# A change to a kernel

A Trainium2 kernel in raw Bass. Each change is traced through the code before it is run; then its result is given, and at the end why.

## The inputs

From the reference program:

~~~python
kernel_name = 'mk_seq_postln_d1_jaxref_r4_c802eb'
_drawn_inputs = setup_inputs
def setup_inputs(seed: int=0):
    np.random.seed(seed)
    _w = jnp.asarray
    def _L0_attn_setup():
        import jax, jax.numpy as jnp
        import numpy as np
        import math
        D_MODEL = 512
        NUM_HEADS = 16
        HEAD_DIM = D_MODEL // NUM_HEADS
        key = jax.random.key(seed)
        k_x, k_wqkv, k_bqkv, k_wo, k_bo = jax.random.split(key, 5)
        B, S = (2, 512)
        scale = 1.0 / math.sqrt(D_MODEL)
        return {'x': jax.random.normal(k_x, (B, S, D_MODEL), dtype=jnp.float32), 'w_qkv': jax.random.normal(k_wqkv, (3 * D_MODEL, D_MODEL), dtype=jnp.float32) * scale, 'b_qkv': jax.random.normal(k_bqkv, (3 * D_MODEL,), dtype=jnp.float32) * 0.01, 'w_out': jax.random.normal(k_wo, (D_MODEL, D_MODEL), dtype=jnp.float32) * scale, 'b_out': jax.random.normal(k_bo, (D_MODEL,), dtype=jnp.float32) * 0.01}
    _L0_attn_in = _L0_attn_setup()
    def _L0_ffn_setup():
        import jax, jax.numpy as jnp
        import numpy as np
        @jax.custom_vjp
        def ste_sign(x):
            return jnp.sign(x)
        def _ste_fwd(x):
            return (jnp.sign(x), None)
        def _ste_bwd(_, g):
            return (g,)
        ste_sign.defvjp(_ste_fwd, _ste_bwd)
        D_MODEL = 512
        D_HIDDEN = 2048
        key = jax.random.key(seed)
        k_x, k_up, k_dn = jax.random.split(key, 3)
        x = jax.random.normal(k_x, (2, 512, D_MODEL), dtype=jnp.float32)
        up_weight = jax.random.normal(k_up, (D_HIDDEN, D_MODEL), dtype=jnp.float32) * 0.02
        down_weight = jax.random.normal(k_dn, (D_MODEL, D_HIDDEN), dtype=jnp.float32) * 0.02
        up_scale = jnp.ones((D_HIDDEN,), dtype=jnp.float32)
        down_scale = jnp.ones((D_MODEL,), dtype=jnp.float32)
        output_scale = jnp.ones((1,), dtype=jnp.float32)
        return {'x': x, 'up_weight': up_weight, 'down_weight': down_weight, 'up_scale': up_scale, 'down_scale': down_scale, 'output_scale': output_scale}
    _L0_ffn_in = _L0_ffn_setup()
    _d = {'L0_attn_x': _L0_attn_in['x'], 'L0_attn_w_qkv': _L0_attn_in['w_qkv'], 'L0_attn_b_qkv': _L0_attn_in['b_qkv'], 'L0_attn_w_out': _L0_attn_in['w_out'], 'L0_attn_b_out': _L0_attn_in['b_out'], 'L0_ffn_up_weight': _L0_ffn_in['up_weight'], 'L0_ffn_down_weight': _L0_ffn_in['down_weight'], 'L0_ffn_up_scale': _L0_ffn_in['up_scale'], 'L0_ffn_down_scale': _L0_ffn_in['down_scale'], 'L0_ffn_output_scale': _L0_ffn_in['output_scale']}
    _x0 = _d['L0_attn_x']
    _d['L0_attn_x'] = jax.random.normal(jax.random.fold_in(jax.random.key(seed), 1), (2, 1024, 512), dtype=_x0.dtype)
    del _x0
    return _d
def setup_inputs(seed=0):
    import zlib
    import numpy as np
    out = dict(_drawn_inputs(seed))
    spreads = {'L0_ffn_up_scale': (1.0, 0.2), 'L0_ffn_down_scale': (1.0, 0.2)}
    factors = {'L0_attn_b_qkv': 6.112, 'L0_attn_b_out': 6.961}
    for name, (base, spread) in spreads.items():
        noise = np.random.default_rng([zlib.crc32(name.encode()), seed]).standard_normal(out[name].shape)
        drawn = base * np.exp(spread * noise) if base else spread * noise
        out[name] = jnp.asarray(drawn.astype(out[name].dtype))
    for name, factor in factors.items():
        out[name] = (out[name] * factor).astype(out[name].dtype)
    return out
~~~

## The kernel

This version passes the check below. Parts that the changes do not touch are left out, as marked.

~~~python
import numpy as np
import concourse.bass as bass
from concourse import mybir
from contextlib import ExitStack
FP32 = mybir.dt.float32
FP32R = mybir.dt.float32r
BF16 = mybir.dt.bfloat16
ALU = mybir.AluOpType
ACT = mybir.ActivationFunctionType
AXIS_X = mybir.AxisListType.X
P = 128
BATCH, SEQ, D, HEADS, FF = 2, 1024, 512, 16, 2048
HD = D // HEADS
TOKENS = BATCH * SEQ
DC = D // P
GROUPS = D // P
GH = P // HD
HALF = 512
QT = SEQ // P
STEPS = BATCH * GROUPS
SCALE = float(HD) ** -0.5
NEG = -3.0e38
EPS = 1e-5
PIECES = [(f, j, h) for f in range(2) for j in range(4 * (f + 1)) for h in range(GH)]
NP = len(PIECES)
RING = 14
DIAG = [n for n, (f, j, h) in enumerate(PIECES) if j >= 4 * f]
ND = len(DIAG)
PAIRED = [13, 13, 19.6, 19.6, 28, 28, 36, 36, 44, 44, 52, 52]
PAIRED_NORM = [19.7, 19.71, 19.72, 19.73, 52.05, 52.06, 52.07, 52.08]
ALONE = [10, 12.4, 15, 17.5, 24, 28, 31.5, 35, 38.5, 42.5, 46, 48.6]
ALONE_NORM = [17.6, 17.61, 17.62, 17.63, 48.7, 48.71, 48.72, 48.73]
MAXIMA = ([0.5, 1.2, 2.1, 2.6, 3.1, 3.6, 10.2, 10.9, 11.6, 12.3, 13.4, 14.3, 15.2, 16.1, 17, 17.9, 18.6, 19.2,
           24.2, 24.9, 25.6, 26.3, 27, 27.6] + [28.5 + 0.8 * u for u in range(24)])
BLOCK = [(4.2, 0.72), (13.3, 1.25), (28.3, 0.62), (36.3, 0.66)]
EVICT = [13.05, 28.05, 36.05, 44.05]
KEEP = [15.8, 31, 39, 47]
FILL = [18.5, 34, 48.2, 50]
UNITS = [(h, i, c) for f in range(2) for h in range(GH) for i in range(4 * f, 4 * f + 4) for c in range(f + 1)]
NU = len(UNITS)
NU0 = 4 * GH
NU1 = 24
NB = 4
PROJ = [(0, 0), (1, 0), (0, 1), (1, 1)]
PARTS = [(0, 0), (1, 0), (0, 1)]
VT = TOKENS // P
VSTAGE = 3
NJOBS = 18
CH = TOKENS // HALF
TT = HALF // P
HM = FF // P
FIRST_UP = NP * STEPS + 0.5
def wait(eng, sem, value):
    if value > 0:
        eng.wait_ge(sem, value)
def piece_cols(n):
    f, j, _ = PIECES[n]
    lo = max(HALF * f, P * j)
    return lo, HALF * (f + 1) - lo, lo - HALF * f
def plan():
    todo = []
    def put(slot, what, s=0, n=0):
        todo.append((slot, len(todo), (what, s, n)))
# ... lines 64 to 74 left out
            put(-190 + 10 * k, "stack", 0, k - 1)
        if k == 1:
            for c in range(DC):
                put(-179, "wv", 0, c)
    put(-155, "stack", 0, NB - 1)
    for n in range(8):
        put(-155, "x", 1, n)
    put(-155, "ones", 0)
    lone = 4
    for j in range(VT):
        for q in range(4):
            at = -150 + 4 * j + q
            put(at, "v", j, q)
            if j >= lone:
                u = 4 * (j - lone) + q
                put(at, "max", 0, u)
                if u == NU1 - 1:
                    put(at, "shift", 0, 0)
        put(at, "vout", j)
    for k, at in enumerate((-114, -106, -90, -86)):
        for m in range(12):
            put(at + 0.3 * m, "proj", 1, 12 * k + m)
        put(at + 5, "full", 1, k)
        put(at + 5, "high", 1, k)
        put(at + 6.5, "keep", 1, k)
        put((-104.5, -97, -81.5, -77)[k], "stack", 1, k)
    put(-104, "v_rows", 0)
    put(-1, "ones", 1)
    put(0.9, "row_max", 0, 1)
    put(1.2, "shift", 0, 1)
    for s in range(STEPS):
        t = NP * s
# ... lines 107 to 109 left out
        for g, at in enumerate(PAIRED if paired else ALONE):
            put(t + at, "pv", s, g)
            put(t + at, "sum", s, g)
        for q, at in enumerate(PAIRED_NORM if paired else ALONE_NORM):
            put(t + at, "norm", s, q)
        if s + 1 < STEPS:
            for u, at in enumerate(MAXIMA):
                put(t + at, "max", s + 1, u)
            put(t + 27.9, "shift", s + 1, 0)
            put(t + 47.2, "row_max", s + 1, 1)
            put(t + 48.2, "shift", s + 1, 1)
            put(t + 17, "v_rows", s + 1)
        if s + 2 < STEPS:
            for k, (at, each) in enumerate(BLOCK):
                for m in range(12):
                    put(t + at + each * m, "proj", s + 2, 12 * k + m)
                put(t + EVICT[k], "full", s + 2, k)
                put(t + EVICT[k] + 0.05, "high", s + 2, k)
                put(t + KEEP[k], "keep", s + 2, k)
                put(t + FILL[k], "stack", s + 2, k)
    for g in range(1, GROUPS):
        at = -81 if g == 1 else NP * (2 * g - 3) + 44.5
        put(at, "w_high", g)
        for c in range(DC):
            put(at, "w_low", g, c)
    late = NP * (STEPS - 2)
    put(late + 16, "consts")
    for k in range(NJOBS):
        put(late + (4 * k - 1.5 if k > 1 else -0.2), "job", 0, k)
        put(late + 4 * k + 6, "sign", 0, k)
    last = NP * (STEPS - 1)
    put(last + 1, "fetch", 0)
    put(last + 1, "fetch_x", 0)
    for i in range(4):
        put(last + 6 + i, "split", 0, i)
        put(last + 6 + 3 * i, "bias", 0, i)
        for m in range(12):
            put(last + 12 + 4 * i + 0.33 * m, "attn", 0, 12 * i + m)
        put(last + 16.2 + 4 * i, "y", 0, i)
        put(last + 31 + 1.5 * i, "norm1", 0, i)
        put(last + 34 + 2.5 * i, "turn", 0, i)
    put(last + 30, "std1", 0)
    for i in range(CH):
        t = FIRST_UP + 16 * i
        for m in range(HM):
            put(t + m, "up", i, m)
            if i < CH - 1 or m < HM - 2:
                put(t + m + 2.5, "down", i, m)
        if i == CH - 1:
            for q in range(TT):
                put(t + 17, "finish", i, q)
        for q in range(TT):
            put(t + 17.55, "z", i, q)
            put(t + 18.6 + q, "ln2", i, q)
            put(t + 19.5 + q, "out", i, q)
        if i + 1 < CH:
            put(t - 4 if i else t - 2, "fetch", i + 1)
            put(t + 0.5, "fetch_x", i + 1)
            for q in range(TT):
                put(t + 2.2 + 0.7 * q, "split", i + 1, q)
                put(t + 3 + q, "bias", i + 1, q)
                for m in range(12):
                    put(t + 5.2 + 2 * q, "attn", i + 1, 12 * q + m)
# ... lines 173 to 176 left out
def build(nc, x_rows, x_cols, w_qk, w_v, b_qk, b_v, w_out, b_out, up_w, down_w, up_s, down_s, out_s, out):
    top = ExitStack()
    with top:
        def sem(name):
            return top.enter_context(nc.semaphore(name))
        def sb(ctx, name, shape, dt, side=None):
            return ctx.enter_context(nc.sbuf_tensor(name, shape, dt, side=side))
        def pb(name):
            return top.enter_context(nc.psum_tensor(name, [P, HALF], FP32))
        heads_dram = nc.dram_tensor("heads_t", [GROUPS, P, TOKENS], FP32, kind="Internal").ap()
        qk_dram = nc.dram_tensor("qk_parts", [2, NB, P, 2, HALF], FP32, kind="Internal").ap()
        v_dram = nc.dram_tensor("v_all", [GROUPS, BATCH, P, QT, P], FP32, kind="Internal").ap()
# ... lines 189 to 194 left out
        s_wl = sem("w_low_ready")
# ... lines 196 to 202 left out
        s_vs = [sem(f"v_tile_stored{i}") for i in range(VSTAGE)]
        s_vl = [sem(f"v_rows_loaded{i}") for i in range(2)]
        s_proj = sem("projection_done")
        s_qk = sem("qk_high_ready")
        s_lo = sem("qk_low_ready")
# ... lines 208 to 217 left out
        s_score = sem("scores_ready")
# ... lines 219 to 225 left out
        s_sign = sem("late_weights_ready")
# ... lines 227 to 229 left out
        s_hl = sem("heads_loaded")
        s_hh = sem("heads_high_ready")
        s_hlo = sem("heads_low_ready")
# ... lines 233 to 235 left out
        s_y = sem("y_ready")
# ... lines 237 to 260 left out
        std1 = sb(top, "std1", [P, TT], FP32)
# ... lines 262 to 265 left out
        h1_even = sb(top, "h1_even", [P, TT, D], FP32)
# ... lines 267 to 276 left out
        stack = [stack0, stack1]
# ... lines 278 to 281 left out
        ones = sb(left, "ones", [P, HD], FP32)
# ... lines 283 to 294 left out
        late = top.enter_context(ExitStack())
        heads_raw = sb(late, "heads_raw", [P, DC, HALF], FP32)
        t_even = [sb(late, f"t_even_{n}", [P, DC, HALF], FP32R) for n in ("high", "low")]
        x_tile = sb(late, "x_tile", [P, TT, D], FP32)
        t_odd = [sb(late, f"t_odd_{n}", [P, DC, HALF], FP32R) for n in ("high", "low")]
        hid = [sb(late, f"hid_{n}", [P, 3, HALF], FP32R) for n in ("high", "low")]
# ... lines 301 to 304 left out
        turned = [t_even, t_odd]
        h1 = [h1_even, h1_odd]
        wo = [sb(late, f"w_out_{n}", [P, DC, D], FP32R, "right") for n in ("high", "low")]
# ... lines 308 to 314 left out
        ps_proj = pb("ps_proj")
        ps_unit = [pb(f"ps_unit{i}") for i in range(3)]
        ps_score = [pb(f"ps_score{i}") for i in range(2)]
        ps_heads = pb("ps_heads")
        ps_sum = pb("ps_sum")
        v_bank = [ps_heads, ps_sum, ps_score[1]]
        ps_turn = [ps_unit[0], ps_unit[2]]
        ps_attn, ps_turn2 = ps_unit[0], ps_unit[1]
        ps_up = [ps_proj, ps_unit[2]]
        ps_down = [ps_score[0], ps_score[1], ps_heads, ps_sum]
        def proj_bank(s, k):
            return ps_score[0] if s < 2 and (s + k) % 2 else ps_proj
        def score_bank(s, n):
            return (ps_score + [ps_proj, ps_unit[2]])[n % 4] if s == STEPS - 1 else ps_score[n % 2]
        def hidden_used(eng, steps):
            if steps > 0 and steps % HM:
                eng.wait_ge(s_dn, steps - steps // HM)
            elif steps > 0:
                eng.wait_ge(s_dt, TT * (steps // HM))
        def x_piece(b, n):
            f, c = n // DC, n % DC
            p = 8 * b + n
            return c, b * SEQ + f * HALF, p, probs[:, p % RING, :]
# ... lines 338 to 340 left out
        def _(sp):
            def load_x(b, n):
                c, t0, p, dst = x_piece(b, n)
                if p >= RING:
                    sp.wait_ge(s_xh, p - RING + 1)
                    sp.wait_ge(s_xl[0], p - RING + 1)
                sp.dma_start(dst, x_cols[c * P:(c + 1) * P, t0:t0 + HALF]).then_inc(s_x[p % RING], 16)
            def load_w(g):
                if g:
                    sp.wait_ge(s_wl, DC * g)
                sp.dma_start(w_raw[:, :, :, :], w_qk[g]).then_inc(s_wd, 16)
            load_w(0)
            sp.wait_ge(s_wd, 16)
            for n in range(4, 8):
                load_x(0, n)
            sp.dma_start(bias_sb[:, :, :], b_qk).then_inc(s_bias, 16)
            for n in range(4):
                sp.wait_ge(s_x[n], 16)
            sp.dma_start(wv_raw[:, :, :], w_v).then_inc(s_wvd, 16)
            for n in range(8):
                load_x(1, n)
            sp.dma_start(v_bias, b_v.partition_broadcast(P)).then_inc(s_bv, 16)
            load_w(1)
            for what, s, n in todo:
                if what == "v_rows":
                    for i in range(VSTAGE):
                        sp.wait_ge(s_vs[i], 16 * len([j for j in range(QT * (s % 2 + 1)) if j % VSTAGE == i]))
                    wait(sp, s_pv, NP * (s - 1))
                    sp.dma_start(v_rows[:, s % 2, :, :], v_dram[s // 2, s % 2]).then_inc(s_vl[s % 2], 16)
                if what == "w_low" and n == DC - 1 and 0 < s < GROUPS - 1:
                    load_w(s + 1)
                if what == "keep":
                    k = NB * s + n
                    sp.wait_ge(s_qk, k + 1)
                    sp.wait_ge(s_lo, k + 1)
                    wait(sp, s_stack[n], 48 * (s - 1))
                    sp.dma_start(qk_dram[s % 2, n], parts[:, k % 2, :, :].bitcast(FP32)).then_inc(s_keep[k % 2], 16)
                if what == "stack":
# ... lines 379 to 383 left out
                    if s == 1 and n > 1:
                        sp.wait_ge(s_vp, VT)
                    wait(sp, s_score, NP * (s - 2) + (16, 32, NP, NP)[n])
                    for quad, part in enumerate(((0, 0, 1), (0, 1, 0))[t]):
                        sp.dma_start(stack[s % 2][quad * HD:(quad + 1) * HD, 1 - t, f, :, :].bitcast(FP32),
# ... lines 389 to 406 left out
                if what == "job":
                    if n == 0:
                        sp.wait_ge(s_proj, NB * STEPS)
                    wait(sp, s_sign, n - 1)
                    if n in (2, 3):
                        sp.wait_ge(s_wol, n - 1)
# ... lines 413 to 415 left out
                        src = (up_w, down_w)[(n - 2) // 8][(n - 2) % 8 // 2, :, (n % 2) * 2 * HALF:(n % 2 + 1) * 2 * HALF]
                    sp.dma_start(raw[:, n % 2, :], src).then_inc(s_raw[n % 2], 16)
                if what == "fetch":
                    f, b = s % 2, s // 2
                    sp.wait_ge(s_st[f], 16 * (2 * (GROUPS - 1) + b + 1))
                    if s == 0:
                        sp.wait_ge(s_score, NP * (STEPS - 1))
                        sp.wait_ge(s_unit, NU * (STEPS - 1))
                    wait(sp, s_hh, DC * s)
                    wait(sp, s_hlo, DC * s)
                    sp.dma_start(heads_raw[:, :, :], heads_dram[:, :, s * HALF:(s + 1) * HALF]
                                 .rearrange("c p t -> p c t")).then_inc(s_hl, 16)
                if what == "fetch_x":
                    for i in range(TT):
                        wait(sp, s_h1, TT * (s - 1) + i + 1)
                        sp.dma_start(x_tile[:, i, :], x_rows[s * HALF + i * P:s * HALF + (i + 1) * P, :]).then_inc(s_xt[i], 16)
                if what == "out":
                    sp.wait_ge(s_o, TT * s + n + 1)
                    sp.dma_start(out[s * HALF + n * P:s * HALF + (n + 1) * P, :], out_sb[:, n % 2, :]).then_inc(s_os[n % 2], 16)
# ... lines 435 to 437 left out
        def _(pool):
            nc.gpsimd.memset(causal[:, :], 0.0).then_inc(s_const, 1)
            nc.gpsimd.memset(ident[:, :], 0.0).then_inc(s_const, 1)
            nc.gpsimd.memset(ones[:, :], 1.0).then_inc(s_const, 1)
            nc.gpsimd.memset(maxes[:, :, :], NEG).then_inc(s_const, 1)
            nc.gpsimd.memset(eps[:, :], EPS).then_inc(s_const, 1)
# ... lines 444 to 448 left out
            for what, s, n in todo:
                if what == "x" and s == 1:
                    c, t0, p, src = x_piece(1, n)
                    pool.wait_ge(s_xh, p + 1)
                    nc.gpsimd.tensor_tensor(xs[1][:, c, t0:t0 + HALF], src, xs[0][:, c, t0:t0 + HALF].bitcast(FP32),
                                            ALU.subtract).then_inc(s_xl[1], 1)
                if what == "w_low":
                    pool.wait_ge(s_wh, s + 1)
                    nc.gpsimd.tensor_tensor(ws[1][:, n, :, :], w_raw[:, n, :, :], ws[0][:, n, :, :].bitcast(FP32),
                                            ALU.subtract).then_inc(s_wl, 1)
                if what == "wv":
                    pool.wait_ge(s_wvh, n + 1)
                    nc.gpsimd.tensor_tensor(wv[1][:, n, :], wv_raw[:, n, :], wv[0][:, n, :].bitcast(FP32),
                                            ALU.subtract).then_inc(s_wvl, 1)
                if what == "ones":
                    pool.wait_ge(s_wl, DC * (s + 1))
                    pool.wait_ge(s_lo, NB * (s + 1))
                    pool.wait_ge(s_xl[1], 8)
                    pool.wait_ge(s_wvl, DC)
                    if s == 1:
                        pool.wait_ge(s_one, 1)
                        pool.wait_ge(s_vp, VT)
                    nc.gpsimd.memset(stack[s][96:98, 0, :, :].bitcast(FP32), 1.0).then_inc(s_one, 1)
                    pool.wait_ge(s_one, s + 1)
                if what == "high":
                    k = NB * s + n
                    pool.wait_ge(s_qk, k + 1)
                    nc.gpsimd.tensor_tensor(parts[:, k % 2, 1, :], qk_full[:, :], parts[:, k % 2, 0, :].bitcast(FP32),
                                            ALU.subtract).then_inc(s_lo, 1)
                if what == "score" and n in DIAG:
                    pool.wait_ge(s_exp, NP * s + n + 1)
                    tile = probs[:, (NP * s + n) % RING, 0:P]
                    nc.gpsimd.affine_select(out=tile, in_=tile, compare_op=ALU.is_ge, fill=0.0, base=0,
# ... lines 482 to 503 left out
        def _(act):
# ... lines 505 to 507 left out
            for what, s, n in todo:
# ... lines 509 to 547 left out
                if what == "sign":
                    act.wait_ge(s_raw[n % 2], 16 * (n // 2 + 1))
                    src = raw[:, n % 2, :]
                    if n < 2:
                        nc.scalar.activation(wo[0][:, 2 * n:2 * n + 2, :].rearrange("p c e -> p (c e)"), src,
                                             ACT.Copy).then_inc(s_sign, 1)
                    elif n < 10:
                        nc.scalar.activation(up_sb[:, 2 * (n - 2):2 * (n - 1), :, :].rearrange("p m c e -> p (m c e)"),
                                             src, ACT.Sign).then_inc(s_sign, 1)
                    else:
                        if n == 10:
                            for k in range(NB):
                                act.wait_ge(s_stack[k], 48 * STEPS)
                            act.wait_ge(s_lo, NB * STEPS)
                        nc.scalar.activation(down_sb[:, 2 * (n - 10):2 * (n - 9), :].rearrange("p m e -> p (m e)"),
                                             src, ACT.Sign).then_inc(s_sign, 1)
                if what == "split":
                    if n == 0:
                        act.wait_ge(s_hl, 16 * (s + 1))
                        wait(act, s_up, HM * (s - 1))
                        if s == 1:
                            act.wait_ge(s_score, NP * STEPS)
                    nc.scalar.activation(turned[s % 2][0][:, n, :], heads_raw[:, n, :], ACT.Copy).then_inc(s_hh, 1)
                if what == "std1":
                    act.wait_ge(s_mom, TT)
                    nc.scalar.activation(std1[:, :], mom1[:, :, 1], ACT.Sqrt, bias=eps[:, :]).then_inc(s_sq1, TT)
                if what == "ln1":
                    act.wait_ge(s_mom, TT * s + n + 1)
                    nc.scalar.activation(std1[:, n:n + 1], mom1[:, n, 1:2], ACT.Sqrt, bias=eps[:, :]).then_inc(s_sq1, 1)
                if what == "turn":
                    act.wait_ge(s_tt, TT * s + n + 1)
                    nc.scalar.activation(turned[s % 2][0][:, :, n * P:(n + 1) * P],
                                         ps_turn2[:, :].rearrange("p (c q) -> p c q", c=DC),
                                         ACT.Copy).then_inc(s_th, 1)
                if what == "up":
                    if s == 0 and n == 0:
                        act.wait_ge(s_c2, 64)
                        act.wait_ge(s_score, NP * STEPS)
                    act.wait_ge(s_up, HM * s + n + 1)
# ... lines 587 to 593 left out
        def _(dve):
# ... lines 595 to 598 left out
            for what, s, n in todo:
# ... lines 600 to 641 left out
                if what == "norm":
                    f, q = n // 4, n % 4
                    cols = slice(q * P, (q + 1) * P)
                    dve.wait_ge(s_pv, NP * s + (NP if f else 4 * GH))
                    if q == 0:
                        wait(dve, s_norm, QT * s + n)
                        wait(dve, s_st[1 - f], 16 * (s + f))
                    nc.vector.reciprocal(heads_sb[:, cols], ps_sum[:, cols]).then_inc(s_rc, 1)
                    dve.wait_ge(s_rc, QT * s + n + 1)
                    nc.vector.tensor_tensor(heads_sb[:, cols], ps_heads[:, cols], heads_sb[:, cols],
                                            ALU.mult).then_inc(s_norm, 1)
                if what == "split":
                    dve.wait_ge(s_hh, DC * s + n + 1)
                    nc.vector.tensor_tensor(turned[s % 2][1][:, n, :], heads_raw[:, n, :],
                                            turned[s % 2][0][:, n, :].bitcast(FP32), ALU.subtract).then_inc(s_hlo, 1)
                if what == "y":
                    if n == 0 and s == 1:
                        dve.wait_ge(s_pv, NP * STEPS)
                    dve.wait_ge(s_at, TT * s + n + 1)
                    dve.wait_ge(s_xb, TT * s + n + 1)
                    nc.vector.tensor_tensor(x_tile[:, n, :], ps_attn[:, :], x_tile[:, n, :], ALU.add).then_inc(s_y, 1)
                    dve.wait_ge(s_y, TT * s + n + 1)
                    nc.vector.bn_stats(stats[:, 0, :], x_tile[:, n, :]).then_inc(s_bn, 1)
                    bn += 1
                    dve.wait_ge(s_bn, bn)
                    wait(dve, s_rs, rs)
                    nc.vector.bn_aggr(mom1[:, n, :], stats[:, 0, :]).then_inc(s_mom, 1)
                if what == "std1":
                    dve.wait_ge(s_sq1, TT)
                    nc.vector.reciprocal(rstd1[:, :], std1[:, :]).then_inc(s_rs, 1)
                    rs += 1
                    dve.wait_ge(s_rs, rs)
                if what == "ln1":
                    dve.wait_ge(s_sq1, TT * s + n + 1)
                    nc.vector.reciprocal(rstd1[:, n:n + 1], std1[:, n:n + 1]).then_inc(s_rs, 1)
                    rs += 1
                    dve.wait_ge(s_rs, rs)
                if what in ("norm1", "ln1"):
                    if s == 0 and n == 0:
                        for i in range(VSTAGE):
                            dve.wait_ge(s_vs[i], 16 * len(range(i, VT, VSTAGE)))
                    wait(dve, s_zr, TT * (s - 1))
                    if s == 1 and n == 0:
                        dve.wait_ge(s_pv, NP * STEPS)
                    nc.vector.tensor_scalar(h1[s % 2][:, n, :], x_tile[:, n, :], mom1[:, n, 0:1], rstd1[:, n:n + 1],
                                            ALU.subtract, ALU.mult).then_inc(s_h1, 1)
                if what == "turn":
# ... lines 689 to 726 left out
        def _(pe):
            for what, s, n in todo:
                if what == "proj":
# ... lines 730 to 736 left out
                    if b == 0 and k == 0 and wp == 1:
                        pe.wait_ge(s_wl, DC * g + c + 1)
                    if s < 2 and t == 0 and m < DC:
                        pe.wait_ge(s_xh, 8 * b + DC * f + c + 1)
                    if s < 2 and t == 0 and xp == 1:
                        pe.wait_ge(s_xl[b], DC * f + c + 1)
                    if m == 0:
                        wait(pe, s_qk, NB * s + k - (s == 0 or s == 1 and k > 0))
                    mm = nc.tensor.matmul(proj_bank(s, k)[:, :], ws[wp][:, c, t, :], xs[xp][:, c, t0:t0 + HALF],
                                          start=(m == 0), stop=(m == 11))
                    if m == 11:
                        mm.then_inc(s_proj, 1)
                if what == "v":
                    j = s
# ... lines 751 to 765 left out
                    if n == 3:
                        mm.then_inc(s_vp, 1)
                if what == "max":
                    h, i, c = UNITS[n]
                    width = P * (i % 4 + 1) if c == i // 4 else HALF
                    f = i // 4
                    if n == 0 or n == NU0:
                        pe.wait_ge(s_stack[2 * f], 48 * (s + 1))
                        pe.wait_ge(s_stack[2 * f + 1], 48 * (s + 1))
                    if n == 2:
                        wait(pe, s_ml, 2 * s)
                    if n == NU1:
                        pe.wait_ge(s_ml, 2 * s + 1)
                    wait(pe, s_max, NU * s + n - 2)
                    nc.tensor.matmul(ps_unit[n % 3][:, 0:width], stack[s % 2][0:96, 1, f, h, i % 4 * P:(i % 4 + 1) * P],
                                     stack[s % 2][0:96, 0, c, h, 0:width], start=True, stop=True).then_inc(s_unit, 1)
                if what == "shift":
                    if s == 0 and n == 0:
                        pe.wait_ge(s_const, 7)
                    if n == 0:
                        pe.wait_ge(s_max, NU * s + NU1 - 2)
                    else:
                        pe.wait_ge(s_mc, s + 1)
                    nc.tensor.transpose(ps_turn[n][0:NU0, 0:P], row_max[:, :] if n else maxes[:, 0, 0:NU0],
                                        ident[:, :]).then_inc(s_mt, 1)
                if what == "score":
                    f, j, h = PIECES[n]
                    lo, width, _ = piece_cols(n)
                    off = P if width == P else 0
                    if n == 0:
                        pe.wait_ge(s_md[0], 32 * (s + 1))
                        if s < 2:
                            pe.wait_ge(s_one, s + 1)
                        if s == 0:
                            pe.wait_ge(s_qk, 2 * NB - 1)
                            pe.wait_ge(s_ve, VT)
                    if n == 4 * GH:
                        pe.wait_ge(s_md[1], 32 * (s + 1))
                    if s == STEPS - 1 and n == 2:
                        pe.wait_ge(s_qk, NB * STEPS)
                    if s == STEPS - 1 and n == 3:
                        pe.wait_ge(s_ml, 2 * STEPS)
                    if s < STEPS - 1 or n < 2:
                        wait(pe, s_exp, NP * s + n - 1)
                    elif n > 3:
                        pe.wait_ge(s_exp, NP * s + n - 3)
                    nc.tensor.matmul(score_bank(s, n)[:, 0:width + off],
                                     stack[s % 2][0:98, 0, j // 4, h, j % 4 * P:(j % 4 + 1) * P],
                                     stack[s % 2][0:98, 1, f, h, lo - off - HALF * f:lo + width - HALF * f],
                                     start=True, stop=True).then_inc(s_score, 1)
                if what in ("pv", "sum"):
# ... lines 817 to 822 left out
                    for h in range(GH):
# ... lines 824 to 832 left out
                        else:
                            pe.wait_ge(s_exp, NP * s + k + 1)
                        nc.tensor.matmul(ps_heads[rows, at:at + width], v_rows[:, s % 2, j, rows], tile, **args)
                if what == "attn":
                    i, m = n // 12, n % 12
                    (wp, xp), c = PARTS[m // DC], m % DC
                    if n == 0:
                        pe.wait_ge(s_hlo, DC * (s + 1))
                        if s == 0:
                            pe.wait_ge(s_ml, 2 * STEPS)
                            pe.wait_ge(s_sign, 2)
                            pe.wait_ge(s_wol, 2)
                    if m == 0:
                        wait(pe, s_y, TT * s + i)
                    mm = nc.tensor.matmul(ps_attn[:, :], turned[s % 2][xp][:, c, i * P:(i + 1) * P], wo[wp][:, c, :],
                                          start=(m == 0), stop=(m == 11))
                    if m == 11:
                        mm.then_inc(s_at, 1)
                if what == "turn":
                    pe.wait_ge(s_h1, TT * s + n + 1)
                    wait(pe, s_tl, TT * s + n)
                    if s == 0 and n == 0:
                        pe.wait_ge(s_max, NU * STEPS)
                    for c in range(DC):
                        mm = nc.tensor.transpose(ps_turn2[:, c * P:(c + 1) * P], h1[s % 2][:, n, c * P:(c + 1) * P],
                                                 ident[:, :])
                    mm.then_inc(s_tt, 1)
                if what == "up":
                    if n == 0:
                        pe.wait_ge(s_tl, TT * (s + 1))
                        if s == 0:
                            pe.wait_ge(s_sign, NJOBS)
                            pe.wait_ge(s_exp, NP * STEPS - 1)
                    if s == 0 and n == 1:
                        pe.wait_ge(s_exp, NP * STEPS)
                    wait(pe, s_hr, HM * s + n - 1)
                    for m in range(2 * DC):
                        mm = nc.tensor.matmul(ps_up[n % 2][:, :], up_sb[:, n, m % DC, :],
                                              turned[s % 2][m // DC][:, m % DC, :],
                                              start=(m == 0), stop=(m == 2 * DC - 1))
                    mm.then_inc(s_up, 1)
                if what == "down":
                    pe.wait_ge(s_hdl, HM * s + n + 1)
                    if s == 0 and n == 0:
                        pe.wait_ge(s_exp, NP * STEPS)
                    for i in range(TT):
                        if s == 0 and n == 0 and i == 2:
                            pe.wait_ge(s_norm, QT * STEPS)
                        if n == 0:
                            wait(pe, s_z, TT * (s - 1) + i + 1)
# ... lines 883 to 886 left out
                        if n == HM - 1 and i < TT - 1:
                            mm.then_inc(s_dt, 1)
                    if n == HM - 1:
                        mm.then_inc(s_dt, 1)
# ... lines 891 to 899 left out
def kernel(L0_attn_x, L0_attn_w_qkv, L0_attn_b_qkv, L0_attn_w_out, L0_attn_b_out, L0_ffn_up_weight,
# ... lines 901 to 923 left out
    args = [nc.dram_tensor(name, a.shape, FP32, kind="ExternalInput").ap() for name, a in arrays.items()]
    out = nc.dram_tensor("out", (TOKENS, D), FP32, kind="ExternalOutput").ap()
# ... lines 926 to 929 left out
~~~

## The check

Each version is built for the chip and then run in the instruction-level simulator with its race detector on. The run must end, and the outputs must be finite and agree with the reference within bounds. A version can fail by a data race, a semaphore race, a deadlock, NaN or inf, wrong values, a read of memory that it has not written, or a refusal by the build. The simulator fills memory that was never written with NaN and refuses most reads of bytes that still belong to an earlier tile. The race detector takes semaphore waits and drains, with what follows from them, as order. Queue order serves between TensorE's matmuls and transposes, except in the row-tile case below; on another engine it does not order a compute instruction's write after an earlier compute instruction's read, whatever the distance. It also counts as data races, when nothing orders them, two engines on one PSUM bank and 32-partition quadrant, reads included; two matmuls from different row tiles of one tiling mode into one bank and quadrant; and two Pool instructions in which different Q7 cores both read or both write the same 16 partitions, the cores being counted from each operand's start partition. A wait on an engine's compute instruction covers its earlier compute instructions. Most reads of SBUF or PSUM bytes last written under another tensor's name are refused, padding included.

## Change 1, to the kernel above

~~~diff
--- before.py
+++ after.py
@@ -30,16 +30,14 @@
 PAIRED_NORM = [19.7, 19.71, 19.72, 19.73, 52.05, 52.06, 52.07, 52.08]
 ALONE = [10, 12.4, 15, 17.5, 24, 28, 31.5, 35, 38.5, 42.5, 46, 48.6]
 ALONE_NORM = [17.6, 17.61, 17.62, 17.63, 48.7, 48.71, 48.72, 48.73]
-MAXIMA = ([0.5, 1.2, 2.1, 2.6, 3.1, 3.6, 10.2, 10.9, 11.6, 12.3, 13.4, 14.3, 15.2, 16.1, 17, 17.9, 18.6, 19.2,
-           24.2, 24.9, 25.6, 26.3, 27, 27.6] + [28.5 + 0.8 * u for u in range(24)])
-BLOCK = [(4.2, 0.72), (13.3, 1.25), (28.3, 0.62), (36.3, 0.66)]
-EVICT = [13.05, 28.05, 36.05, 44.05]
-KEEP = [15.8, 31, 39, 47]
-FILL = [18.5, 34, 48.2, 50]
-UNITS = [(h, i, c) for f in range(2) for h in range(GH) for i in range(4 * f, 4 * f + 4) for c in range(f + 1)]
+MAXIMA = ([10.2 + 0.55 * u for u in range(5)] + [13.4 + 0.55 * u for u in range(11)]
+          + [25.2 + 0.6 * u for u in range(5)] + [28.4 + 0.7 * u for u in range(27)])
+BLOCK = [(1, 2, 4.2, 0.72, 13.05, 15.8, 18.5), (1, 3, 13.3, 0.5, 19.65, 22.4, 24.8),
+         (2, 0, 22, 1.1, 36.05, 38.8, 41.3), (2, 1, 36.3, 0.6, 44.05, 46.8, 49.2)]
+UNITS = [(h, i, c) for f in range(2) for c in range(f + 1) for h in range(GH) for i in range(4 * f, 4 * f + 4)]
 NU = len(UNITS)
 NU0 = 4 * GH
-NU1 = 24
+NU1 = 33
 NB = 4
 PROJ = [(0, 0), (1, 0), (0, 1), (1, 1)]
 PARTS = [(0, 0), (1, 0), (0, 1)]
@@ -78,8 +76,10 @@
                 put(-179, "wv", 0, c)
     put(-155, "stack", 0, NB - 1)
     for n in range(8):
-        put(-155, "x", 1, n)
-    put(-155, "ones", 0)
+        put(-154, "load_x", 1, n)
+        put(-136 + 2 * n, "x", 1, n)
+    put(-153, "load_w", 1)
+    put(-119, "ones", 0)
     lone = 4
     for j in range(VT):
         for q in range(4):
@@ -91,13 +91,13 @@
                 if u == NU1 - 1:
                     put(at, "shift", 0, 0)
         put(at, "vout", j)
-    for k, at in enumerate((-114, -106, -90, -86)):
+    for k, at in enumerate((-114, -106)):
         for m in range(12):
             put(at + 0.3 * m, "proj", 1, 12 * k + m)
         put(at + 5, "full", 1, k)
         put(at + 5, "high", 1, k)
         put(at + 6.5, "keep", 1, k)
-        put((-104.5, -97, -81.5, -77)[k], "stack", 1, k)
+        put((-104.5, -97)[k], "stack", 1, k)
     put(-104, "v_rows", 0)
     put(-1, "ones", 1)
     put(0.9, "row_max", 0, 1)
@@ -115,40 +115,45 @@
         if s + 1 < STEPS:
             for u, at in enumerate(MAXIMA):
                 put(t + at, "max", s + 1, u)
-            put(t + 27.9, "shift", s + 1, 0)
+            put(t + 35.9, "shift", s + 1, 0)
             put(t + 47.2, "row_max", s + 1, 1)
-            put(t + 48.2, "shift", s + 1, 1)
+            put(t + (51.9 if s + 2 < STEPS else 48.2), "shift", s + 1, 1)
             put(t + 17, "v_rows", s + 1)
-        if s + 2 < STEPS:
-            for k, (at, each) in enumerate(BLOCK):
+        for ahead, k, at, each, evict, keep, fill in BLOCK:
+            if s + ahead < STEPS:
                 for m in range(12):
-                    put(t + at + each * m, "proj", s + 2, 12 * k + m)
-                put(t + EVICT[k], "full", s + 2, k)
-                put(t + EVICT[k] + 0.05, "high", s + 2, k)
-                put(t + KEEP[k], "keep", s + 2, k)
-                put(t + FILL[k], "stack", s + 2, k)
+                    put(t + at + each * m, "proj", s + ahead, 12 * k + m)
+                put(t + evict, "full", s + ahead, k)
+                put(t + evict + 0.05, "high", s + ahead, k)
+                put(t + keep, "keep", s + ahead, k)
+                put(t + fill, "stack", s + ahead, k)
     for g in range(1, GROUPS):
-        at = -81 if g == 1 else NP * (2 * g - 3) + 44.5
+        at = NP * (2 * g - 2) + 19.5
         put(at, "w_high", g)
         for c in range(DC):
             put(at, "w_low", g, c)
+        if g + 1 < GROUPS:
+            put(at + 6.5, "load_w", g + 1)
     late = NP * (STEPS - 2)
-    put(late + 16, "consts")
-    for k in range(NJOBS):
-        put(late + (4 * k - 1.5 if k > 1 else -0.2), "job", 0, k)
-        put(late + 4 * k + 6, "sign", 0, k)
+    put(late + 20, "consts")
+    signs = [late + 25, late + 28] + [late + 33 + 5 * k for k in range(8)] + [late + 88, late + 92]
+    signs += [FIRST_UP + 1 + 2 * k for k in range(6)]
+    for k, at in enumerate(signs):
+        put(late + 19.6 if k < 2 else signs[k - 2] + (3.5 if k < 4 else 0.5), "job", 0, k)
+        put(at, "sign", 0, k)
     last = NP * (STEPS - 1)
-    put(last + 1, "fetch", 0)
+    put(late + 30, "fetch", 0)
     put(last + 1, "fetch_x", 0)
+    put(last + 12, "fetch", 1)
     for i in range(4):
-        put(last + 6 + i, "split", 0, i)
+        put(last + 1.4 + i, "split", 0, i)
         put(last + 6 + 3 * i, "bias", 0, i)
         for m in range(12):
-            put(last + 12 + 4 * i + 0.33 * m, "attn", 0, 12 * i + m)
-        put(last + 16.2 + 4 * i, "y", 0, i)
-        put(last + 31 + 1.5 * i, "norm1", 0, i)
-        put(last + 34 + 2.5 * i, "turn", 0, i)
-    put(last + 30, "std1", 0)
+            put(last + 7 + 6 * i + 0.5 * m, "attn", 0, 12 * i + m)
+        put(last + 13.2 + 6 * i, "y", 0, i)
+        put(last + 33.4 + 1.2 * i, "norm1", 0, i)
+        put(last + 36 + 2.5 * i, "turn", 0, i)
+    put(last + 33, "std1", 0)
     for i in range(CH):
         t = FIRST_UP + 16 * i
         for m in range(HM):
@@ -163,7 +168,8 @@
             put(t + 18.6 + q, "ln2", i, q)
             put(t + 19.5 + q, "out", i, q)
         if i + 1 < CH:
-            put(t - 4 if i else t - 2, "fetch", i + 1)
+            if i:
+                put(t - 4, "fetch", i + 1)
             put(t + 0.5, "fetch_x", i + 1)
             for q in range(TT):
                 put(t + 2.2 + 0.7 * q, "split", i + 1, q)
@@ -319,11 +325,13 @@
         ps_sum = pb("ps_sum")
         v_bank = [ps_heads, ps_sum, ps_score[1]]
         ps_turn = [ps_unit[0], ps_unit[2]]
-        ps_attn, ps_turn2 = ps_unit[0], ps_unit[1]
+        ps_attn, ps_turn2 = [[ps_unit[0], ps_unit[1]], [ps_unit[0], ps_unit[0]]], ps_unit[1]
         ps_up = [ps_proj, ps_unit[2]]
         ps_down = [ps_score[0], ps_score[1], ps_heads, ps_sum]
         def proj_bank(s, k):
-            return ps_score[0] if s < 2 and (s + k) % 2 else ps_proj
+            return ps_score[0] if s == 0 and k % 2 or s == 1 and k == 0 else ps_proj
+        def heads_in(s):
+            return heads_raw if s else h1_even
         def score_bank(s, n):
             return (ps_score + [ps_proj, ps_unit[2]])[n % 4] if s == STEPS - 1 else ps_score[n % 2]
         def hidden_used(eng, steps):
@@ -357,18 +365,17 @@
             for n in range(4):
                 sp.wait_ge(s_x[n], 16)
             sp.dma_start(wv_raw[:, :, :], w_v).then_inc(s_wvd, 16)
-            for n in range(8):
-                load_x(1, n)
             sp.dma_start(v_bias, b_v.partition_broadcast(P)).then_inc(s_bv, 16)
-            load_w(1)
             for what, s, n in todo:
                 if what == "v_rows":
                     for i in range(VSTAGE):
                         sp.wait_ge(s_vs[i], 16 * len([j for j in range(QT * (s % 2 + 1)) if j % VSTAGE == i]))
                     wait(sp, s_pv, NP * (s - 1))
                     sp.dma_start(v_rows[:, s % 2, :, :], v_dram[s // 2, s % 2]).then_inc(s_vl[s % 2], 16)
-                if what == "w_low" and n == DC - 1 and 0 < s < GROUPS - 1:
-                    load_w(s + 1)
+                if what == "load_x":
+                    load_x(1, n)
+                if what == "load_w":
+                    load_w(s)
                 if what == "keep":
                     k = NB * s + n
                     sp.wait_ge(s_qk, k + 1)
@@ -419,13 +426,17 @@
                     f, b = s % 2, s // 2
                     sp.wait_ge(s_st[f], 16 * (2 * (GROUPS - 1) + b + 1))
                     if s == 0:
+                        for i in range(VSTAGE):
+                            sp.wait_ge(s_vs[i], 16 * len(range(i, VT, VSTAGE)))
+                    if s > 1:
+                        sp.wait_ge(s_hh, DC * s)
+                        sp.wait_ge(s_hlo, DC * s)
+                    sp.dma_start(heads_in(s)[:, :, :], heads_dram[:, :, s * HALF:(s + 1) * HALF]
+                                 .rearrange("c p t -> p c t")).then_inc(s_hl, 16)
+                if what == "fetch_x":
+                    if s == 0:
                         sp.wait_ge(s_score, NP * (STEPS - 1))
                         sp.wait_ge(s_unit, NU * (STEPS - 1))
-                    wait(sp, s_hh, DC * s)
-                    wait(sp, s_hlo, DC * s)
-                    sp.dma_start(heads_raw[:, :, :], heads_dram[:, :, s * HALF:(s + 1) * HALF]
-                                 .rearrange("c p t -> p c t")).then_inc(s_hl, 16)
-                if what == "fetch_x":
                     for i in range(TT):
                         wait(sp, s_h1, TT * (s - 1) + i + 1)
                         sp.dma_start(x_tile[:, i, :], x_rows[s * HALF + i * P:s * HALF + (i + 1) * P, :]).then_inc(s_xt[i], 16)
@@ -461,8 +472,8 @@
                     nc.gpsimd.tensor_tensor(wv[1][:, n, :], wv_raw[:, n, :], wv[0][:, n, :].bitcast(FP32),
                                             ALU.subtract).then_inc(s_wvl, 1)
                 if what == "ones":
-                    pool.wait_ge(s_wl, DC * (s + 1))
-                    pool.wait_ge(s_lo, NB * (s + 1))
+                    pool.wait_ge(s_wl, DC)
+                    pool.wait_ge(s_lo, NB + 2 * s)
                     pool.wait_ge(s_xl[1], 8)
                     pool.wait_ge(s_wvl, DC)
                     if s == 1:
@@ -565,9 +576,8 @@
                     if n == 0:
                         act.wait_ge(s_hl, 16 * (s + 1))
                         wait(act, s_up, HM * (s - 1))
-                        if s == 1:
-                            act.wait_ge(s_score, NP * STEPS)
-                    nc.scalar.activation(turned[s % 2][0][:, n, :], heads_raw[:, n, :], ACT.Copy).then_inc(s_hh, 1)
+                        act.wait_ge(s_score, NP * (STEPS - 1 + s) if s < 2 else NP * STEPS)
+                    nc.scalar.activation(turned[s % 2][0][:, n, :], heads_in(s)[:, n, :], ACT.Copy).then_inc(s_hh, 1)
                 if what == "std1":
                     act.wait_ge(s_mom, TT)
                     nc.scalar.activation(std1[:, :], mom1[:, :, 1], ACT.Sqrt, bias=eps[:, :]).then_inc(s_sq1, TT)
@@ -652,14 +662,14 @@
                                             ALU.mult).then_inc(s_norm, 1)
                 if what == "split":
                     dve.wait_ge(s_hh, DC * s + n + 1)
-                    nc.vector.tensor_tensor(turned[s % 2][1][:, n, :], heads_raw[:, n, :],
+                    nc.vector.tensor_tensor(turned[s % 2][1][:, n, :], heads_in(s)[:, n, :],
                                             turned[s % 2][0][:, n, :].bitcast(FP32), ALU.subtract).then_inc(s_hlo, 1)
                 if what == "y":
                     if n == 0 and s == 1:
                         dve.wait_ge(s_pv, NP * STEPS)
                     dve.wait_ge(s_at, TT * s + n + 1)
                     dve.wait_ge(s_xb, TT * s + n + 1)
-                    nc.vector.tensor_tensor(x_tile[:, n, :], ps_attn[:, :], x_tile[:, n, :], ALU.add).then_inc(s_y, 1)
+                    nc.vector.tensor_tensor(x_tile[:, n, :], ps_attn[s > 0][n % 2][:, :], x_tile[:, n, :], ALU.add).then_inc(s_y, 1)
                     dve.wait_ge(s_y, TT * s + n + 1)
                     nc.vector.bn_stats(stats[:, 0, :], x_tile[:, n, :]).then_inc(s_bn, 1)
                     bn += 1
@@ -678,8 +688,7 @@
                     dve.wait_ge(s_rs, rs)
                 if what in ("norm1", "ln1"):
                     if s == 0 and n == 0:
-                        for i in range(VSTAGE):
-                            dve.wait_ge(s_vs[i], 16 * len(range(i, VT, VSTAGE)))
+                        dve.wait_ge(s_hlo, DC)
                     wait(dve, s_zr, TT * (s - 1))
                     if s == 1 and n == 0:
                         dve.wait_ge(s_pv, NP * STEPS)
@@ -741,7 +750,7 @@
                     if s < 2 and t == 0 and xp == 1:
                         pe.wait_ge(s_xl[b], DC * f + c + 1)
                     if m == 0:
-                        wait(pe, s_qk, NB * s + k - (s == 0 or s == 1 and k > 0))
+                        wait(pe, s_qk, NB * s + k - (s == 0 or s == 1 and k == 1))
                     mm = nc.tensor.matmul(proj_bank(s, k)[:, :], ws[wp][:, c, t, :], xs[xp][:, c, t0:t0 + HALF],
                                           start=(m == 0), stop=(m == 11))
                     if m == 11:
@@ -771,6 +780,7 @@
                     f = i // 4
                     if n == 0 or n == NU0:
                         pe.wait_ge(s_stack[2 * f], 48 * (s + 1))
+                    if n == 0 or n == 2 * NU0:
                         pe.wait_ge(s_stack[2 * f + 1], 48 * (s + 1))
                     if n == 2:
                         wait(pe, s_ml, 2 * s)
@@ -797,7 +807,7 @@
                         if s < 2:
                             pe.wait_ge(s_one, s + 1)
                         if s == 0:
-                            pe.wait_ge(s_qk, 2 * NB - 1)
+                            pe.wait_ge(s_qk, NB + 1)
                             pe.wait_ge(s_ve, VT)
                     if n == 4 * GH:
                         pe.wait_ge(s_md[1], 32 * (s + 1))
@@ -843,8 +853,8 @@
                             pe.wait_ge(s_sign, 2)
                             pe.wait_ge(s_wol, 2)
                     if m == 0:
-                        wait(pe, s_y, TT * s + i)
-                    mm = nc.tensor.matmul(ps_attn[:, :], turned[s % 2][xp][:, c, i * P:(i + 1) * P], wo[wp][:, c, :],
+                        wait(pe, s_y, TT * s + i - (s == 0))
+                    mm = nc.tensor.matmul(ps_attn[s > 0][i % 2][:, :], turned[s % 2][xp][:, c, i * P:(i + 1) * P], wo[wp][:, c, :],
                                           start=(m == 0), stop=(m == 11))
                     if m == 11:
                         mm.then_inc(s_at, 1)
@@ -861,10 +871,11 @@
                     if n == 0:
                         pe.wait_ge(s_tl, TT * (s + 1))
                         if s == 0:
-                            pe.wait_ge(s_sign, NJOBS)
                             pe.wait_ge(s_exp, NP * STEPS - 1)
                     if s == 0 and n == 1:
                         pe.wait_ge(s_exp, NP * STEPS)
+                    if s == 0:
+                        pe.wait_ge(s_sign, 3 + n // 2)
                     wait(pe, s_hr, HM * s + n - 1)
                     for m in range(2 * DC):
                         mm = nc.tensor.matmul(ps_up[n % 2][:, :], up_sb[:, n, m % DC, :],
@@ -872,6 +883,8 @@
                                               start=(m == 0), stop=(m == 2 * DC - 1))
                     mm.then_inc(s_up, 1)
                 if what == "down":
+                    if s == 0:
+                        pe.wait_ge(s_sign, 11 + n // 2)
                     pe.wait_ge(s_hdl, HM * s + n + 1)
                     if s == 0 and n == 0:
                         pe.wait_ge(s_exp, NP * STEPS)
~~~

### Trace

1. Hunks in order.
   - Schedule constants: MAXIMA, BLOCK (now with an `ahead` field), UNITS order, NU1 24 to 33.
   - Prologue: x pieces of batch 1 spread out, `load_x` and `load_w` become todo items, "ones" 0 moves to -119, only blocks k=0,1 of step 1 remain there.
   - Step loop: block k=2,3 for s+1 and k=0,1 for s+2. w_high/w_low move to NP*(2g-2)+19.5.
   - Late jobs: new sign times. fetch 0 goes early into `h1_even`, and fetch 1 is early too.
   - `ps_attn` becomes two banks for s=0; `proj_bank` changes; `heads_in` is added.
   - Waits change in fetch, fetch_x, ones, split, norm1, proj, max, score, attn, up and down.

2. Lengths. PIECES has f=0: 4*4=16 and f=1: 8*4=32, so NP=48, NU0=16, STEPS=8. UNITS is f=0: 16, then f=1 c=0: 16 and c=1: 16, so NU=48. MAXIMA gives 5+11+5+27=48, which agrees.

3. Are max operands loaded when units run? Stack n follows `stack[...][..., 1-t, f]`, with k=2f+t by the wait `s_stack[2 * f]`. Units 0–15 wait on stacks 0 and 1 at n=0. Units 16–31 (f=1, c=0) need the f=1 queries and the c=0 keys; the wait at n=16 is on `s_stack[2]`. Units 32–47 (c=1) need the f=1 keys; the wait at 2*NU0=32 is on `s_stack[3]`. Which t is the query? Parts (0,0,1) go to index 1-t=1 for t=0, and the max lhsT reads index 1, so t=0 is the query and stack 2 is the f=1 query. This closes on `if n == 0 or n == 2 * NU0:`.

4. Does the maxima bookkeeping survive the UNITS order? DVE "max" is left out. It wrote `maxes` columns from UNITS; for f=1 the two c values were adjacent and now lie 16 apart. The "row_max" lines are unseen. If they used (f, c, row) indices, order is immaterial. Shift 0 reads `maxes[:, 0, 0:NU0]`, filled by units 0–15, and waits for s_max ≥ NU*s+31, which covers them. The unseen remainder cannot be judged.

5. NU1=33 and the ps_turn banks. ps_turn[0]=ps_unit[0]. Unit 32 uses bank 2, and 33 uses bank 0. Shift 0 waits for NU1-2=31 units, i.e. units 0–30. Unit 30 is the last bank 0 user before 33, so bank 0 is evacuated. Unit 33 waits `s_ml, 2*s+1`. In the plan, "shift" s+1,0 at t+35.9 must sit between units 30 and 33. The 27 units from index 21 are at 28.4+0.7*v; index 32 is v=11: 36.1, and index 33 is v=12: 36.8. So the shift stands before unit 32. On PE it waits for 31 units done; unit 31 at 35.4 is issued, so no cycle follows.
   In the prologue the shift follows u=32. Lone max units run from j=4 to j=15, 48 in all; `put(at, "shift")` follows u=32. Shift 0 is in bank 0, unit 32 in bank 2: fine.
   The second shift uses ps_unit[2] at t+51.9, that is 3.9 into the next step. The next step's unit 2 waits `s_ml, 2*s`. Its time is t+48+11.3, later than 51.9. For the last transition it stays 48.2. Score n=16 of the next step waits s_md[1]: at position 16, after 3.9. Good.

6. Projection order and banks. PE order of blocks per step s: (s+1,2) at 4.2, (s+1,3) at 13.3, (s+2,0) at 22, (s+2,1) at 36.3. In global order this is k=2,3 of s+1, then k=0,1 of s+2, so s_qk numbering NB*s+k stays in sequence. In the prologue step 0 has k 0..3, then step 1 k=0,1; step 0's loop then does (1,2),(1,3),(2,0),(2,1). Good.
   Banks: step 0 k odd is ps_score[0]; step 1 k=0 is ps_score[0], others ps_proj. Sequence: 00 proj, 01 score0, 02 proj, 03 score0, 10 score0, 11 proj, 12 proj. The wait value for s=1,k=0 is NB+0 = 4, all evictions, since the subtraction applies only for k==1. For (1,1), 4+1-1=4: block (0,2) on proj is evicted. For (1,2), value 6: all evicted. Good.

7. Score 0 uses ps_score[0] for n even; the last projection there is (1,0), s_qk count 5. The wait `NB + 1` = 5 matches. v_bank includes ps_score[1] and ps_heads and is closed by `s_ve, VT`. Does ps_proj later collide? Block (1,2) waits 6. Good.

8. Weights timing. g = s//2 or s%4? `heads` fetch waits per b and `v_dram[s // 2, s % 2]` give g=s//2, b=s%2. Projection (2,0) at step 0, t+22 needs w group 1; w_high 1 is at 0+19.5. Does the last user of group 0, (1,3), finish before? It runs 13.3+0.5*11=18.8, issued before 19.5. In general g at NP*(2g-2)+19.5: after (2g-1,3) and before (2g,0). The w_low write on Pool waits s_wh, and w_high's own wait on s_proj is left out. If it waits for NB*2*g projections, the count at that point is 8 for g=1: consistent with (1,3) done.
   `wp == 1` waits `s_wl` at b=0, k=0 only; later blocks follow on PE. The load of raw g waits `DC*g`: load_w(1) waits s_wl≥4, and w_raw also needs high read done; s_wl implies s_wh of group 0. load_w(g+1) at +26 waits DC*(g+1), after w_low g in the list. No cycle.

9. "ones" at -119. `s_wl ≥ DC`, `s_lo ≥ NB+2s`: for s=0, 4; for s=1, 6. At s=1 the item stands at -1, and blocks (1,0),(1,1) are at about -109 and -101, so 6 is reached. xs lo of batch 1 on Pool: "x" items at -136..-122, before -119, so `s_xl[1] ≥ 8` follows on Pool itself. The memset of stack rows 96:98 shares its place with earlier tenants, presumably w_raw or similar; stack1 could overlay something still used by later blocks, since the waits dropped from 8 to 6 and `DC*(s+1)` to DC. Formerly, for s=1, s_wl ≥ 8 was met by w_low 1 at -81. Whether anything in that region depended on it is in left-out allocation lines. "stack" lines for stack1 carry the same unseen waits.

10. x of batch 1 loads. load_x(1,n): p=8+n, ring 14; for p≥14, waits s_xh ≥ p-13 and s_xl[0] ≥ p-13: 1, 2. Items sit at -154 in the SP list, after "stack" 0 at -155, so SP may block on the s_lo of step 0 first; those chains need only batch 0. Act/Pool "x" 1 at -136 comes after v tiles at -150+. Do v tiles of batch 1 need x? VT=16, j≥8 at -118, after -122. Good. For (1,0) at -114: `s_xh, 8+...`, good. The probs slots used by pieces of x are reused by exp from score 0, after the projections; x lows are complete before "ones" 0, which score 0 waits on through s_one.

11. Stack for step 1, n>1: `if s == 1 and n > 1: sp.wait_ge(s_vp, VT)`, and `wait(sp, s_score, NP*(s-2)+...)` is negative. Stack(1,2) is at 18.5 of step 0, after v. On SP it follows "v_rows" 1 at t+17, which waits for v stores and s_pv NP*0: fine. Stack(s+2,0) at t+41.3 waits s_score ≥ NP*s+16; score 16 is at t+16: fine. Stack(s+2,1) at t+49.2 waits NP*s+32, good. Stack(s+1,2) at t+18.5 waits NP*(s-1)+48 = NP*s: previous step done. All met, and max readers of the old stack step finished earlier in PE order. Is that waited for? The writer of stack[s%2] step s+2 must follow the max of step s, which stands before its scores on PE. Closed by the `s_score` wait: a wait on a PE matmul covers PE's earlier ones, the max units of step s included. Units of f=1, c=0 read keys in stack 1 (k=1), written after score 32. Stack 0 holds f=0 queries, read by units 0–15. Good.

12. Keep pairs: parts k%2 needs s_keep and is in unseen lines; keep order remains sequential. Keep (s+1,3) at 22.4, next eviction (s+2,0) at 36.05, (s+2,1) at 44.05, then (s+2,2) at 61.05. high at +0.05. Fine. Projection (s+1,3) starts at 13.3 with eviction of (s+1,2) at 13.05. Block (1,2) ends 4.2+7.92=12.1. Block (2,0) ends 22+12.1=34.1, (2,1) ends 42.9. Good.

13. Last step. score_bank uses ps_proj with n%4==2 and ps_unit[2]. It waits `s_qk, NB*STEPS`: at s=6, blocks (7,2),(7,3) finish within step 6. Good; BLOCK with s+2≥STEPS skips.

14. attn at s=0. Banks alternate ps_unit[0], ps_unit[1]; it waits s_ml ≥ 16 for row-max, fully after units. Is unit 1 (last used by unit 46) evacuated? s_ml 2*STEPS derives from all maxima through row_max. ps_turn2=ps_unit[1] also serves "turn" 0 at last+36; turn n=0 waits `s_h1 ≥ 1`, which follows y 0..3 through std1's `s_mom, TT`. So attn i=1,3 was read. Waits: `s_y, i-1`: i=2 waits 1, i=3 waits 2. For s=1, i=0 waits 4. Good. At s=1 both entries are ps_unit[0], leaving ps_unit[1] to turn.
   Shift s=7,1 at late+48.2 is in ps_unit[2]: fine.

15. PE order of attn: last+7. split 0 at last+1.4 on Act waits s_hl 16, then s_score ≥ 48*7=336, which covers all scores of step 6. turned[0]=t_even overlays earlier tenants in the late area. DVE split writes t_even low after s_hh. Formerly fetch waited for s_unit ≥ NU*7 too, on SP, and the split followed it through s_hl. Now split has only s_score ≥ 336. Score 335 is issued on PE at last-1; units of step 7 (s_unit up to 384) were issued before. Units of step 6 certainly precede. Act's wait on a PE instruction covers PE's earlier ones, so this closes.
   s=1 split waits s_score 384 as before; for s>1 it is 384, redundant.

16. fetch 0 to h1_even at late+30. Who reads h1_even before? It is a `top` tensor, 8 KiB per partition; the previous norm1 guard on s_vs suggests v staging lies there under a shared view, and fetch waits all s_vs. The name `heads_in(0)` is written by DMA under the same name. Shapes: h1_even [P, TT, D] = [128,4,512]; heads [P, DC=4, 512]: agree; dtype FP32. fetch waits `s_st[0] ≥ 16*(6+0+1)=112`. s_st[f] counts stores for f over steps; 7 stores reach step 6 (g=3,b=0), whose f=0 store comes at norm time late+17.6 or so. So fetch at late+30 can be met. Fetch 1: s_st[1] ≥ 112, i.e. step 6's f=1 store at late+48.73, and fetch at last+12: fine.

17. Does fetch 1 into heads_raw have its guards? heads_raw is in `late`, overlaying earlier tensors. fetch 1 stands at last+12, after fetch_x 0 at last+1, on the same SP queue. fetch_x 0 waits `s_score, NP*(STEPS-1)` and `s_unit, NU*(STEPS-1)`; SP holds those for later. It formerly came at FIRST_UP-2 but with fetch 0 as first heads_raw writer under equal waits. So the region was free then already. For s=1 the old waits s_hh ≥ 4 concerned the shared buffer and are now unneeded. fetch 2 waits s_hh ≥ 8 and s_hlo ≥ 8: covers chunk 1. Good.

18. norm1 writes h1_even at s=0 after DVE `s_hlo, DC`: split lows done, and each waited s_hh, so Act reads are done too. Good. Is the DVE at last+33.4 after split? Yes.

19. Jobs. Sign k on Act: times signs[0]=late+25, 28, 33..68, 88, 92, then FIRST_UP+1,3,..11. late=288, FIRST_UP=384.5. job k≥2 at signs[k-2]+0.5 or 3.5; it waits s_sign ≥ n-1, satisfied by sign n-2. Job 2 at late+28.5, job 3 at late+31.5, job 4 at late+33.5. Job 0 at late+19.6 waits `s_proj, 32`: last projection (7,3) is at step 6 13.3..18.8, so fine; fetch 0 at late+30 sits between. Jobs 2,3 wait `s_wol ≥ 1, 2`; s_wol comes from Pool or DVE at "sign" 0,1. Fine. Is raw's memory free? It waited s_proj only, before as now.

20. up_sb writes: signs 2–9 at late+33.. while step 6 and 7 are running. up_sb overlays whatever late allowed; earlier signs ran at late+14 onward, so writes are now later, not earlier. down_sb: n==10 waits s_stack 48*STEPS and s_lo 32. Stack (7,3) finishes in step 6. Times late+88: good. The last signs at FIRST_UP+1+2k, k=0..5 are n=12..17.

21. Up waits `s_sign, 3 + n//2`: sign job 2 gives up m=0,1, count 3. n=15: 10. Matches. Down `11 + n//2`: job 10 covers down 0,1, count 11; n=15: 18=NJOBS. Later chunks' downs follow on PE after down 15 of s=0, their ups after up 15. Act deadlock? down n at t+n+2.5, with sign 12 (n=4,5: count 13) at FIRST_UP+1; sign 17 at FIRST_UP+11 for down 14,15 at 16.5+. Act's "up" items wait s_up. Up n=11 at FIRST_UP+11 on Act waits PE up 11, which precedes PE down 9 (at 11.5) and follows down 8 at 10.5, needing sign count 15 = sign 14 at FIRST_UP+5. No cycle. SP: job 17 at signs[15]+0.5=FIRST_UP+7.5 waits sign 15. SP items "fetch_x 1" at FIRST_UP+0.5 wait s_h1 1..4, done earlier. fetch 2 at FIRST_UP+12 waits s_hh 8. "out" 0 at +19.5 is later. Good.

22. Up n=0 formerly waited all NJOBS; that also ordered the down weights, for which down now has its own wait. "consts" at late+20 is on SP/Act unseen; its bytes might overlay w or x tensors still live until (7,3), at late+18.8. It moved from 16 to 20, consistent.

23. PSUM: up n=0 on ps_proj, n=1 on ps_unit[2], guarded by s_exp 383 and 384. Down bank guards are unchanged. Attn s=0 in the last step on units 0 and 1, scores in unit 2 and proj: disjoint. Turn c=0 wait s_max stays.

24. Weighing. The riskiest new access is fetch 0 writing `h1_even` early; it closes on the s_vs waits, and norm1's overwrite on `dve.wait_ge(s_hlo, DC)`. What stays open is the left-out overlay of stack1, w and t_even, and the row_max layout. The printed lines show consistent guards, so the forecast is a pass.

Verdict before the run: it passes the check (chance of passing: 71 in 100).

### Result

The version passed the check.

## Why change 1 passed

A near version deadlocked:

~~~text
DeadlockException: Deadlock detected!
simulate(): machine quiescent with 52 timeline(s) still parked — deadlock:
  core 0 I-136: parked on SemWait { wait: SyncWait { sync_type: semaphore, id: 135, ant_name: Some("qk_low_ready"), wait_mode: sem_ge_imm, wait_value: Some(7), wait_reg: None }, receive_overhead_ns: 0 }
  core 0 I-1654: parked on SemWait { wait: SyncWait { sync_type: semaphore, id: 151, ant_name: Some("scores_ready"), wait_mode: sem_ge_imm, wait_value: Some(15), wait_reg: None }, receive_overhead_ns: 4 }
[cut]
~~~

From that version to this one:

~~~diff
--- before.py
+++ after.py
@@ -118,5 +118,5 @@
             put(t + 35.9, "shift", s + 1, 0)
             put(t + 47.2, "row_max", s + 1, 1)
-            put(t + 51.9, "shift", s + 1, 1)
+            put(t + (51.9 if s + 2 < STEPS else 48.2), "shift", s + 1, 1)
             put(t + 17, "v_rows", s + 1)
         for ahead, k, at, each, evict, keep, fill in BLOCK:
@@ -473,5 +473,5 @@
                                             ALU.subtract).then_inc(s_wvl, 1)
                 if what == "ones":
-                    pool.wait_ge(s_wl, DC * (s + 1))
+                    pool.wait_ge(s_wl, DC)
                     pool.wait_ge(s_lo, NB + 2 * s)
                     pool.wait_ge(s_xl[1], 8)
~~~

The riskiest spot is Pool's own queue at "ones" for step 1, placed at -1. `w_low` for group 1 now stands at `NP * (2 * g - 2) + 19.5`, which is 19.5, and Pool itself increments `s_wl` there. The near version still waited `DC * (s + 1)`, 8, while group 0 gives only 4, so Pool waited for its own later instructions. The passing `pool.wait_ge(s_wl, DC)` asks for 4.

The message fits: `qk_low_ready` waits for 7. Six come from step 0's four blocks and step 1's first two; the seventh is `high` for block (1, 2), behind the stuck item. The waiter is likely the `keep` of that block. The wait of `scores_ready` for 15 is likely downstream, since Pool also masks probability tiles.

The near version's other line would likely have stopped a later step, not run alone. In the last step, score 3 waits `s_ml` for `2 * STEPS`. A shift at 51.9 is 3.9 into that step, likely behind score 3 on TensorE; 48.2 is 0.2 into it.

The rule comes from the code: an in-order queue cannot wait for an increment that stands later on itself.

On a chip. No chip run of this version is shown, and a pass in the simulator leaves that open.

The trace in hindsight. The forecast was right. One detail is false but harmless: in step 11 the `s_score` value for step 1 with n > 1 is `NP * (1 - 2) + NP`, which is 0 and not negative; `wait` skips it all the same. The reasons were incomplete. Step 9 met the reduced wait only as possibly lost protection and did not see that 8 could never arrive, since `w_low` 1 stands at 19.5 on the same queue. Step 5 noted that the last shift "stays 48.2" without the reason, score 3's wait. Steps 4, 9, 16 and 22 leaned on left-out layouts or a guess, such as v staging under `h1_even`. The pass settles in the simulator the doubts about stack1, row_max and consts.

To carry over. When work on a queue is moved later, check every wait of that same engine standing before it, and lower any count that only the moved work would reach, if what the wait guards does not need that work; a consumer's wait must likewise come after its producer on one queue.
